# A change to a kernel

A Trainium2 kernel in raw Bass. Each change is traced through the code before it is run; then its result is given, and at the end why.

## The inputs

From the reference program:

~~~python
kernel_name = 'mk_macaron_d1_jaxref_r8_6e96cd'
~~~

The reference program's inputs, by name, type and shape:

~~~text
L0_attn_x: float32 [4, 1024, 256]
L0_attn_WQ: float32 [2048, 256]
L0_attn_bQ: float32 [2048]
L0_attn_WK: float32 [512, 256]
L0_attn_bK: float32 [512]
L0_attn_WV: float32 [512, 256]
L0_attn_bV: float32 [512]
L0_attn_proj: float32 [2048, 256]
L0_ffn_w_gate_router: float32 [8, 256]
L0_ffn_w_gate_proj: float32 [8, 96, 256]
L0_ffn_w_up_proj: float32 [8, 96, 256]
L0_ffn_w_down_proj: float32 [8, 256, 96]
~~~

## The kernel

This version passes the check below. Parts that the changes do not touch are left out, as marked.

~~~python
from contextlib import ExitStack
import numpy as np
import concourse.bass as bass
from concourse import mybir
F32 = mybir.dt.float32
F32R = mybir.dt.float32r
BF16 = mybir.dt.bfloat16
U32 = mybir.dt.uint32
ALU = mybir.AluOpType
ACT = mybir.ActivationFunctionType
AX = mybir.AxisListType
P = 128
B, T, D = 4, 1024, 256
KD = D // P
TILES = B * T // P
E, FE = 8, 96
F = E * FE
FB = F // P
CT = 4
CN = CT * P
CHUNKS = TILES // CT
# ... lines 22 to 30 left out
class Chain:
    def __init__(self, nc, eng, sem, base, spare):
        self.nc, self.eng, self.sem, self.base, self.spare, self.n = nc, eng, sem, base, spare, 0
# ... lines 34 to 41 left out
def load_table(nc, act, warm, function):
    act.wait_ge(warm["set"], 1)
# ... lines 44 to 48 left out
def prep_buffers(sb):
    return {
        "stats": sb("stats", [P, CT, 6]), "mv": sb("mv", [P, CT, 2]), "veps": sb("veps", [P, CT]),
        "rstd": sb("rstd", [P, CT]), "xn": sb("xn", [P, CT, D]),
        "xt_hi": sb("xt_hi", [P, 2, KD, CN], F32R), "xt_lo": sb("xt_lo", [P, 2, KD, CN], F32R),
        "lg_t": sb("lg_t", [2 * E, CN]), "lg": sb("lg", [P, CT, E]),
        "top": sb("top", [P, CT, 8]), "top_i": sb("top_i", [P, CT, 8], U32), "top_f": sb("top_f", [P, CT, 2]),
        "gap": sb("gap", [P, CT]), "th": sb("th", [P, CT]), "spare": sb("spare", [P, 1]),
        "prob": sb("prob", [P, CT, 2]), "one1": sb("one1", [P, CT, E]), "one2": sb("one2", [P, CT, E]),
        "wrep": sb("wrep", [P, CT, P]),
# ... lines 59 to 66 stand in the diff
        self.lg_made, self.lg_t_done, self.lg_tok_made = sem("lg_made"), sem("lg_t_done"), sem("lg_tok_made")
        self.gap_done, self.th_done, self.prob_done = sem("gap_done"), sem("th_done"), sem("prob_done")
        self.one_done, self.wstep, self.wrep_done = sem("one_done"), sem("wstep"), sem("wrep_done")
        self.consts_set = sem("consts_set")
        self.gate_made, self.up_made = sem("gate_made"), sem("up_made")
# ... lines 72 to 81 stand in the diff
        tt, buf = self.nc.gpsimd.tensor_tensor, self.buf
        prob, one1, one2, wrep = (buf[n] for n in ("prob", "one1", "one2", "wrep"))
        steps = 2
        share = [P, CT, E, P // E]
# ... lines 86 to 88 left out
        tt(one1[:, :, :], one1[:, :, :], prob[:, :, 0:1].broadcast_to([P, CT, E]), ALU.mult).then_inc(self.wstep, 1)
        tt(one2[:, :, :], one2[:, :, :], prob[:, :, 1:2].broadcast_to([P, CT, E]), ALU.mult).then_inc(self.wstep, 1)
# ... lines 91 to 93 left out
        tt(wrep[:, :, :].rearrange("p k (e o) -> p k e o", e=E),
           one1[:, :, :].rearrange(once, o=1).broadcast_to(share),
           one2[:, :, :].rearrange(once, o=1).broadcast_to(share), ALU.add).then_inc(self.wrep_done, 1)
    def xt_high(self, act, c, par, k, bank):
        act.wait_ge(self.xt_made, KD * c + k + 1)
        self.nc.scalar.activation(self.buf["xt_hi"][:, par, k, :], bank, ACT.Copy).then_inc(self.xt_hi_done, 1)
    def logits_out(self, act, c, bank):
        act.wait_ge(self.lg_made, c + 1)
        self.nc.scalar.activation(self.buf["lg_t"][:, :], bank[0:2 * E, :], ACT.Copy).then_inc(self.lg_t_done, 1)
    def pair_weights(self, act, c):
        buf, copy = self.buf, self.nc.scalar.activation
        act.wait_ge(self.gap_done, c + 1)
        copy(buf["th"][:, :], buf["gap"][:, :], ACT.Tanh, scale=0.5).then_inc(self.th_done, 1)
        act.wait_ge(self.th_done, c + 1)
        copy(buf["prob"][:, :, 0], buf["th"][:, :], ACT.Copy, bias=0.25, scale=0.25)
        copy(buf["prob"][:, :, 1], buf["th"][:, :], ACT.Copy, bias=0.25, scale=-0.25).then_inc(self.prob_done, 1)
# ... lines 110 to 116 stand in the diff
        chain.settle_first()
# ... lines 118 to 126 stand in the diff
                                                buf["rstd"][:, k:k + 1], ALU.subtract, ALU.mult)
        last.then_inc(self.xn_done, 1)
    def xt_low(self, dve, c, par, k, bank):
        dve.wait_ge(self.xt_hi_done, KD * c + k + 1)
        self.nc.vector.tensor_tensor(self.buf["xt_lo"][:, par, k, :], bank, as_f32(self.buf["xt_hi"][:, par, k, :]),
                                     ALU.subtract).then_inc(self.xt_lo_done, 1)
    def top_two(self, dve, c, bank):
        nc, buf = self.nc, self.buf
# ... lines 135 to 137 left out
        parts = bank[:, 0:CT * 2 * E].rearrange("p (k a e) -> p k e a", a=2, e=E)
# ... lines 139 to 143 left out
        nc.vector.tensor_tensor(buf["gap"][:, :], top[:, :, 0], top[:, :, 1], ALU.subtract).then_inc(self.gap_done, 1)
# ... lines 145 to 148 left out
        chain.link(nc.vector.tensor_copy(buf["top_f"][:, :, :], top_i[:, :, 0:2]))
        chain.settle()
        i8 = self.consts["iota"][:, :].rearrange("p (k e) -> p k e", e=E)
        for r in range(2):
            last = nc.vector.tensor_tensor(buf[f"one{r + 1}"][:, :, :], i8,
                                           buf["top_f"][:, :, r:r + 1].broadcast_to([P, CT, E]), ALU.is_equal)
# ... lines 155 to 161 stand in the diff
    def transpose(self, c, k, bank):
        for t in range(CT):
            last = self.nc.tensor.transpose(bank[:, t * P:(t + 1) * P], self.buf["xn"][:, t, k * P:(k + 1) * P],
                                            self.consts["ident"][:, :])
        last.then_inc(self.xt_made, 1)
    def logits(self, pe, c, par, bank):
        pe.wait_ge(self.xt_lo_done, KD * (c + 1))
# ... lines 169 to 173 left out
    def logits_by_token(self, pe, c, bank, waited=False):
# ... lines 175 to 180 left out
    def product(self, pe, out, block_of, par, waits=()):
        terms = [(k, a, b) for a, b in split_terms("gu_hi", "gu_lo", self.buf["xt_hi"], self.buf["xt_lo"])
                 for k in range(KD)]
        for i, (k, a, b) in enumerate(terms):
            for sem_, value in dict(waits).get(i, ()):
                pe.wait_ge(sem_, value)
            last = self.nc.tensor.matmul(out, self.w[a][:, k, block_of], b[:, par, k, :],
                                         start=i == 0, stop=i == len(terms) - 1)
        return last
    def first_gate(self, pe, bank):
        self.product(pe, bank, slice(0, P), 0).then_inc(self.gate_made, 1)
    def first_up(self, pe, bank):
        self.product(pe, bank, slice(F, F + P), 0).then_inc(self.up_made, 1)
# ... lines 194 to 199 left out
def moe_phase(nc, name, x, consts, w, banks, prep, warm, load=None, store=None, fold=None, after=None):
    put_off = fold is None
    ident, iota = consts["ident"], consts["iota"]
    with ExitStack() as ctx:
        def sb(n, shape, dt=F32):
            return ctx.enter_context(nc.sbuf_tensor(f"{name}_{n}", shape, dt))
        def sem(n):
            return ctx.enter_context(nc.semaphore(f"{name}_{n}"))
# ... lines 208 to 213 left out
        gate_ps = [banks["s"][0][:, i * CN:(i + 1) * CN] for i in range(2)]
        up_ps = [banks["s"][1][:, i * CN:(i + 1) * CN] for i in range(2)]
        wb_ps, dn_ps, misc_ps = banks["q"][0][:, :], [banks["q"][1], banks["q"][2]], banks["q"][3][:, :]
        early_ps = banks["q"][2][:, :]
        halves = [(slice(n * 2 * P, (n + 1) * 2 * P), bank.rearrange("p (k c) -> p k c", k=KD))
                  for n, bank in enumerate(first_transposes_banks(banks))]
        gate_made, up_made, wb_made = prep.gate_made, prep.up_made, sem("wb_made")
# ... lines 221 to 224 left out
        if load is not None:
            raw_gu = sb("raw_gu", [P, KD, 2 * F])
            raw_dn = fold.aw["raw_dn"]
# ... lines 228 to 262 stand in the diff
                        for r in range(1, R):
                            sp.dma_start(repeats[r - 1], load["attn"][n + "_repeats"][r]).then_inc(rep_in[i], 16)
                if store is not None:
                    stores = [(c * CT, CT) for c in range(CHUNKS - 1)] + [(t, 1) for t in range(TILES - CT, TILES)]
                    for t, n in stores:
                        sp.wait_ge(dn_free, t + n + 2)
                        sp.dma_start(store["out"][:, t:t + n, :], x[:, t:t + n, :]).then_inc(store["sem"], 16)
                    sp.wait_ge(store["sem"], 16 * len(stores))
# ... lines 271 to 281 stand in the diff
                total = load["attn"][("wq", "proj")[i]][0]
                flat = total.rearrange("p g d -> p (g d)")
                n = i * (R - 1) + r
                pool.wait_ge(rep_in[i], 16 * (R - 1))
                need(pool, folded, n)
                nc.gpsimd.tensor_tensor(flat, flat, repeats[r], ALU.add).then_inc(folded, 1)
            def add_biases():
                bq = load["attn"]["bq"][0]
                for r in range(1, R):
                    need(pool, bq_folded, r - 1)
                    nc.gpsimd.tensor_tensor(bq[:, 0, :], bq[:, 0, :], bq[:, r, :], ALU.add).then_inc(bq_folded, 1)
            if load is None:
                with pool.Fori(2, CHUNKS) as c:
                    prep.rstd_of(pool, c)
# ... lines 296 to 303 stand in the diff
                        nc.gpsimd.memset(fold.aw["wk"][:, :, D + 1], 0.0).then_inc(wk_ready, 1)
                        add_head_group(0, 0)
                    elif c == 4:
                        add_head_group(0, 1)
                        add_head_group(0, 2)
                    elif c == 5:
# ... lines 310 to 314 left out
            prep.token_weights(pool, CHUNKS - 1, wb_made)
            if load is not None:
                for n in ("proj", "wv", "bv", "bq", "wk", "wq"):
                    fold.part_low(pool, n)
                after.rstd_of(pool, 0)
# ... lines 320 to 332 stand in the diff
                    act.wait_ge(arrived, 16)
                    nc.scalar.activation(high, raw, ACT.Copy).then_inc(whigh, 1)
            def silu(c, fb):
                n = c * FB + fb
                act.wait_ge(gate_made, n + 1)
                need(act, gu_done, n - 1)
                nc.scalar.activation(sg[:, fb % 2, :], gate_ps[fb % 2], ACT.Silu).then_inc(silu_done, 1)
# ... lines 340 to 342 left out
            def chunk(c, par, last, first=False):
# ... lines 344 to 364 left out
                silu(c, 3)
                hi(c, par, 3)
                silu(c, 4)
                if not last:
                    prep.pair_weights(act, c + 1)
                hi(c, par, 4)
# ... lines 371 to 389 stand in the diff
                silu(0, 3)
                prep.logits_out(act, 1, misc_ps)
                hi(0, 0, 2)
                hi(0, 0, 3)
                silu(0, 4)
# ... lines 395 to 406 left out
            if fold is not None:
                fold.act(act)
                for n, (half, bank) in enumerate(halves):
                    act.wait_ge(after.xt_made, n + 1)
                    nc.scalar.activation(xt_hi[:, 1, :, half], bank, ACT.Copy).then_inc(after.xt_hi_done, 1)
                load_table(nc, act, warm, ACT.Exp)
        @block.vector
        def _(dve):
            if load is not None:
                def weight_low(n):
                    _, raw, high, low_part = parts[n]
                    dve.wait_ge(whigh, n + 1)
                    nc.vector.tensor_tensor(low_part, raw, as_f32(high), ALU.subtract).then_inc(wlow, 1)
            def gate_up(c, fb):
                n = c * FB + fb
                dve.wait_ge(silu_done, n + 1)
                dve.wait_ge(up_made, n + 1)
                nc.vector.tensor_tensor(gu[:, fb % 2, :], sg[:, fb % 2, :], up_ps[fb % 2], ALU.mult).then_inc(gu_done, 1)
            def weigh(c, fb):
                n = c * FB + fb
                dve.wait_ge(wb_made, c + 1)
                dve.wait_ge(gu_done, n + 1)
                nc.vector.tensor_tensor(hid[:, fb % 2, :], gu[:, fb % 2, :], wb_ps, ALU.mult).then_inc(hid_done, 1)
            def low(c, par, fb):
                n = c * FB + fb
                dve.wait_ge(hi_done, n + 1)
                nc.vector.tensor_tensor(h_lo[:, par, fb, :], hid[:, fb % 2, :], as_f32(h_hi[:, par, fb, :]),
                                        ALU.subtract).then_inc(lo_done, 1)
            def residual(c, k):
# ... lines 436 to 453 stand in the diff
                    prep.xt_low(dve, c + 1, 1 - par, 1, misc_ps)
                for k in range(CT):
                    if not first and not (put_off and last and k >= CT - KD):
                        residual(c - 1, k)
                    if k == 0:
# ... lines 459 to 472 stand in the diff
                if not last:
                    prep.top_two(dve, c + 1, misc_ps)
                gate_up(c, 4)
                low(c, par, 3)
                weigh(c, 4)
                gate_up(c, 5)
                weigh(c, 5)
# ... lines 480 to 504 stand in the diff
            low(CHUNKS - 1, 1, FB - 1)
            if fold is not None:
                after.statistics(dve, 0)
                after.normalise(dve, 0)
                fold.dve(dve, ident)
# ... lines 510 to 512 left out
            for k in range(CT):
                if fold is not None and k < len(halves):
                    half, bank = halves[k]
                    dve.wait_ge(after.xt_hi_done, k + 1)
                    nc.vector.tensor_tensor(xt_lo[:, 1, :, half], bank, as_f32(xt_hi[:, 1, :, half]),
                                            ALU.subtract).then_inc(after.xt_lo_done, 1)
                residual(CHUNKS - 1, k)
        @block.tensor
        def _(pe):
            def product(*out_block_par_waits):
                return prep.product(pe, *out_block_par_waits)
            def gate(c, par, fb):
                need(pe, silu_done, c * FB + fb - 1)
                product(gate_ps[fb % 2], slice(fb * P, (fb + 1) * P), par).then_inc(gate_made, 1)
            def up(c, par, fb):
                need(pe, gu_done, c * FB + fb - 1)
                product(up_ps[fb % 2], slice(F + fb * P, F + (fb + 1) * P), par).then_inc(up_made, 1)
            def weight(c, par):
                need(pe, hid_done, c * FB)
                prep.weights_by_feature(pe, c, wb_ps).then_inc(wb_made, 1)
            def down(c, par, t):
# ... lines 534 to 540 stand in the diff
                    last = nc.tensor.matmul(dn_ps[t % 2][:, 0:D], a[:, par, fb, t * P:(t + 1) * P], w[b][:, fb, :],
                                            start=i == 0, stop=i == len(terms) - 1)
                last.then_inc(dn_made, 1)
            def hidden(c, par, fb, made=False):
                if not made:
                    gate(c, par, fb)
# ... lines 547 to 550 left out
            def chunk(c, par, first, last):
                hidden(c, par, 0, made=first)
                if first:
                    prep.transposes(pe, c + 1, 0, misc_ps)
                hidden(c, par, 1)
                if first:
                    prep.transposes(pe, c + 1, 1, misc_ps)
                for t in range(CT):
                    if not first and not (put_off and last and t >= CT - KD):
                        down(c - 1, 1 - par, t)
                    if not last and not first and t % (CT // KD) == 0:
                        prep.transposes(pe, c + 1, t // (CT // KD), misc_ps)
                hidden(c, par, 2)
                if not last:
                    prep.logits(pe, c + 1, 1 - par, misc_ps)
                gate(c, par, 3)
                if not last:
                    pe.wait_ge(prep.lg_t_done, c + 2)
                up(c, par, 3)
                if not last:
                    prep.logits_by_token(pe, c + 1, misc_ps, waited=True)
# ... lines 572 to 594 stand in the diff
                gate(0, 0, 3)
                up(0, 0, 3)
                prep.logits(pe, 1, 1, misc_ps)
                gate(0, 0, 4)
                prep.logits_by_token(pe, 1, misc_ps)
                up(0, 0, 4)
# ... lines 601 to 607 left out
            if fold is not None:
                pe.wait_ge(att_in, 16 * 9)
                pe.wait_ge(dn_free, CT * (CHUNKS - 1) + 2)
                fold.pe(pe, [((silu_done, CHUNKS * FB - 1), (gu_done, CHUNKS * FB - 1)),
                             ((silu_done, CHUNKS * FB), (gu_done, CHUNKS * FB))])
                pe.wait_ge(hid_done, CHUNKS * FB)
                pe.wait_ge(after.xn_done, 1)
                for n, bank in enumerate(first_transposes_banks(banks)):
# ... lines 616 to 619 left out
                    last.then_inc(after.xt_made, 1)
# ... lines 621 to 627 left out
class Fold:
    VW = D + 2
    def __init__(self, nc, aw, banks, sb, sem):
        self.nc, self.aw, self.banks = nc, aw, banks
        VW = self.VW
        self.a_hi, self.a_lo = sb("a_hi", [P, KD, D], F32R), sb("a_lo", [P, KD, D], F32R)
        self.b_hi, self.b_lo = sb("b_hi", [P, KD, VW], F32R), sb("b_lo", [P, KD, VW], F32R)
        self.b_f = sb("b_f", [P, KD, VW])
        self.y_bias, self.v_bias = sb("y_bias", [P, KD]), sb("v_bias", [P, D + 1])
        self.made, self.high, self.pad = sem("fold_made"), sem("fold_high"), sem("fold_pad")
        self.parts = {n: (sb(f"{n}_hi", [P, NG, c], F32R), sb(f"{n}_lo", [P, NG, c], F32R))
                      for n, c in (("proj", D), ("bv", 1), ("bq", 1))}
        names = ("wk", "wv", "wq", "proj", "bv", "bq")
        self.diag = sb("fold_diag", [P, D])
        self.row_made, self.row_read = sem("row_made"), sem("row_read")
        self.part_hi, self.part_lo = ({n: sem(f"{n}_{which}_done") for n in names} for which in ("hi", "lo"))
# ... lines 644 to 659 left out
    def part_low(self, pool, n):
        hi, lo = self.parts[n]
        pool.wait_ge(self.part_hi[n], 1)
        self.nc.gpsimd.tensor_tensor(lo[:, :, :], self.raw(n), as_f32(hi[:, :, :]), ALU.subtract).then_inc(self.part_lo[n], 1)
    def pe(self, pe, used):
# ... lines 665 to 669 left out
        def pairs(a, b, stationary):
# ... lines 671 to 675 left out
        group(row_ps, pairs("bq", "wk", lambda x, g: x[:, g, :].broadcast_to([P, P]))).then_inc(self.row_made, 1)
# ... lines 677 to 709 left out
    def dve(self, dve, ident):
        a_ps, _, row_ps, vbias_ps = self.places()
# ... lines 712 to 730 left out
def attention_phase(nc, x, consts, fold, banks, warm, first, prep):
    ident = consts["ident"]
# ... lines 733 to 737 left out
    RS = QT + CT
# ... lines 739 to 752 left out
    with ExitStack() as ctx:
        def sb(n, shape, dt=F32):
            return ctx.enter_context(nc.sbuf_tensor(f"att_{n}", shape, dt))
        def sem(n):
            return ctx.enter_context(nc.semaphore(f"att_{n}"))
        stats, mv = sb("stats", [P, RS, 6]), sb("mv", [P, RS, 2])
        veps, rstd = sb("veps", [P, RS]), sb("rstd", [P, RS])
        xn = sb("xn", [P, 2, D])
# ... lines 761 to 777 left out
        def t_ps(t):
            g = t - AHEAD
            bank = before_ps(g) if g % 2 == 0 else pt_ps[group0(g) % 2] if other_pt(g) else v_ps
# ... lines 781 to 785 left out
        stats_made, stats_done, rstd_done, xn_done = (sem(n) for n in ("stats_made", "stats_done", "rstd_done", "xn_done"))
        pstep = sem("pstep")
        t_made, xt_hi_done, xt_lo_done = sem("t_made"), sem("xt_hi_done"), sem("xt_lo_done")
# ... lines 789 to 798 left out
        def _(pool):
            def rstd_of(t):
                n = t - CT
                pool.wait_ge(stats_done, n + 1)
                nc.gpsimd.tensor_tensor(veps[:, n % RS:n % RS + 1], mv[:, n % RS, 1:2], consts["eps"][:, 0:1],
                                        ALU.add).then_inc(pstep, 1)
                pool.wait_ge(pstep, n + 1)
                need(pool, xn_done, n + 1 - RS)
                nc.gpsimd.tensor_tensor(rstd[:, n % RS:n % RS + 1], veps[:, n % RS:n % RS + 1], consts["mhalf"][:, 0:1],
                                        ALU.pow).then_inc(rstd_done, 1)
            def v_low(t):
                pool.wait_ge(v_hi_done, t + 1)
                nc.gpsimd.tensor_tensor(v_lo[:, t % VR, :], v_f[:, t % 2, 0:D], as_f32(v_hi[:, t % VR, :]),
                                        ALU.subtract).then_inc(v_done, 1)
# ... lines 813 to 824 left out
        def _(act):
            def xt_high(t):
                four, cols = place(t)
                act.wait_ge(t_made, t - CT + 1)
                nc.scalar.activation(xt_hi[four][:, :, cols], t_ps(t).rearrange("p (k c) -> p k c", k=KD),
                                     ACT.Copy).then_inc(xt_hi_done, 1)
# ... lines 831 to 879 left out
        def _(dve):
            def statistics(t):
                n = t - CT
                need(dve, rstd_done, n + 1 - RS)
                nc.vector.bn_stats(stats[:, n % RS, :], x[:, t, :]).then_inc(stats_made, 1)
                dve.wait_ge(stats_made, n + 1)
                nc.vector.bn_aggr(mv[:, n % RS, :], stats[:, n % RS, :]).then_inc(stats_done, 1)
            def normalise(t):
                n = t - CT
                dve.wait_ge(rstd_done, n + 1)
                need(dve, t_made, n - 1)
                nc.vector.tensor_scalar(xn[:, n % 2, :], x[:, t, :], mv[:, n % RS, 0:1], rstd[:, n % RS:n % RS + 1],
                                        ALU.subtract, ALU.mult).then_inc(xn_done, 1)
            def xt_low(t):
                four, cols = place(t)
                dve.wait_ge(xt_hi_done, t - CT + 1)
                nc.vector.tensor_tensor(xt_lo[four][:, :, cols], t_ps(t).rearrange("p (k c) -> p k c", k=KD),
                                        as_f32(xt_hi[four][:, :, cols]), ALU.subtract).then_inc(xt_lo_done, 1)
# ... lines 898 to 904 left out
            def v_value(t):
                dve.wait_ge(v_made, t + 1)
                need(dve, v_done, t - 1)
                nc.vector.tensor_tensor(v_f[:, t % 2, 0:D + 1], v_ps[:, 0:D + 1], v_bias[:, :],
                                        ALU.add).then_inc(v_f_done, 1)
# ... lines 910 to 914 left out
            def exp_bias(g):
# ... lines 916 to 918 left out
                nc.vector.tensor_scalar(bias[:, g % 2:g % 2 + 1], neg_max[:, g % 2:g % 2 + 1], c, c,
                                        ALU.subtract, ALU.add).then_inc(bias_done, 1)
            def pt_low(g, r):
# ... lines 922 to 925 left out
                nc.vector.tensor_tensor(pt_lo[:, blocks, :].rearrange("p k c -> p (k c)"), pt_ps[G % 2][:, 0:k * P],
                                        as_f32(pt_hi[:, blocks, :]).rearrange("p k c -> p (k c)"),
                                        ALU.subtract).then_inc(pt_lo_done, 1)
# ... lines 929 to 931 left out
            def residual(g):
                dve.wait_ge(pv_made, g + 1)
                dve.wait_ge(inv_done, g + 1)
                nc.vector.scalar_tensor_tensor(x[:, g, :], pv_ps, inv[:, g % 2:g % 2 + 1], x[:, g, :],
                                               ALU.mult, ALU.add).then_inc(x_done, 1)
# ... lines 937 to 990 left out
        def _(pe):
# ... lines 992 to 995 left out
            def transposes(t):
                n, g = t - CT, t - AHEAD
                if g % 2 and other_pt(g):
                    need(pe, pt_lo_done, group0(g) - 1)
                elif g % 2:
                    pe.wait_ge(v_f_done, g + 2)
                else:
                    need(pe, exp_done, g - early(g))
                pe.wait_ge(xn_done, n + 1)
                for k in range(KD):
                    last = nc.tensor.transpose(t_ps(t)[:, k * P:(k + 1) * P], xn[:, n % 2, k * P:(k + 1) * P], ident[:, :])
                last.then_inc(t_made, 1)
            def y(p):
                need(pe, exp_done, 2 * p - 1)
                need(pe, xt_lo_done, 2 * p + 2 - CT)
                four, _ = place(2 * p)
                cols = slice(2 * p % CT * P, (2 * p % CT + 2) * P)
                for m in range(KD):
                    pairs = [(a[:, k, m * P:(m + 1) * P], t[four][:, k, cols])
# ... lines 1015 to 1017 left out
            def v(t):
                four, cols = place(t)
                need(pe, v_f_done, t)
                need(pe, xt_lo_done, min((t - 1) // 2 * 2, STEPS - CT))
                pairs = [(a[four][:, k, cols], w[:, k, :])
                         for a, w in split_terms(xt_hi, xt_lo, b_hi, b_lo) for k in range(KD)]
                group(v_ps[:, 0:VW], pairs).then_inc(v_made, 1)
            def scores(g):
# ... lines 1026 to 1031 left out
                for c0 in range(0, n, CN):
                    width = min(CN, max(n - c0, 2 * P))
                    four, _ = place(g - i + c0 // P)
                    pairs = [(a[:, g // 2 % 2, k, here], t[four][:, k, 0:width])
# ... lines 1036 to 1065 left out
            pe.wait_ge(first.xt_lo_done, 1)
            v(0)
            y(0)
            for g in range(STEPS):
# ... lines 1070 to 1081 left out
                if g == 0:
                    pe.wait_ge(first.xt_lo_done, CT // 2)
# ... lines 1084 to 1096 left out
def build(nc, a, out):
    with ExitStack() as ctx:
        def sb(n, shape, dt=F32):
            return ctx.enter_context(nc.sbuf_tensor(n, shape, dt))
        x = sb("x", [P, TILES, D])
        consts = {
            "ident": sb("ident", [P, P]),
            "iota": sb("iota", [P, CT * E]),
            "mhalf": sb("mhalf", [P, CT]),
            "eps": sb("eps", [P, CT]),
# ... lines 1107 to 1109 left out
            "gu_hi": sb("gu_hi", [P, KD, 2 * F], F32R), "gu_lo": sb("gu_lo", [P, KD, 2 * F], F32R),
# ... lines 1111 to 1128 left out
        load = {
# ... lines 1130 to 1135 left out
            "iota": a["iota"], "ident": a["ident"],
            "ident_b": a["ident_b"], "mask_b": a["mask_b"],
        }
        banks = {
            "s": [ctx.enter_context(nc.psum_tensor(f"s{i}", [P, T], F32)) for i in range(2)],
            "q": [ctx.enter_context(nc.psum_tensor(f"q{i}", [P, CN], F32)) for i in range(4)],
        }
# ... lines 1143 to 1153 stand in the diff
        moe_phase(nc, "moe2", x, consts, w, banks, moe2_prep, warm, store={"out": out_t, "sem": sem("stored")})
def kernel(**inputs):
    import concourse.bacc as bacc
    from concourse.bass_utils import run_bass_kernel_spmd
# ... lines 1158 to 1162 left out
    arrays = {
# ... lines 1164 to 1173 left out
        "iota": np.tile(np.arange(E, dtype=np.float32), (P, CT)),
# ... lines 1175 to 1186 left out
~~~

## The check

Each version is built for the chip and then run in the instruction-level simulator with its race detector on. The run must end, and the outputs must be finite and agree with the reference within bounds. A version can fail by a data race, a semaphore race, a deadlock, NaN or inf, wrong values, a read of memory that it has not written, or a refusal by the build. The simulator fills memory that was never written with NaN and refuses most reads of bytes that still belong to an earlier tile.

## Change 1, to the kernel above

~~~diff
--- before.py
+++ after.py
@@ -59,8 +59,10 @@
     }
 class Prep:
     VSTEPS = 7
-    def __init__(self, nc, x, consts, w, buf, sem, x_in=None):
-        self.nc, self.x, self.consts, self.w, self.x_in = nc, x, consts, w, x_in
+    def __init__(self, nc, x, consts, w, buf, sem, x_in=None, tile_in=None):
+        self.nc, self.x, self.consts, self.w, self.x_in, self.tile_in = nc, x, consts, w, x_in, tile_in
+        self.pairs = 0 if tile_in is None else CT // 2 - 1
+        self.opening = 1 if tile_in is None else CT
         self.buf = buf
         self.stats_done, self.rstd_done, self.xn_done = sem("stats_done"), sem("rstd_done"), sem("xn_done")
         self.xt_made, self.xt_hi_done, self.xt_lo_done = sem("xt_made"), sem("xt_hi_done"), sem("xt_lo_done")
@@ -72,10 +74,10 @@
         self.statstep, self.vstep, self.pstep = sem("statstep"), sem("vstep"), sem("pstep")
     def rstd_of(self, pool, c):
         nc, buf = self.nc, self.buf
-        pool.wait_ge(self.stats_done, c + 1)
+        pool.wait_ge(self.stats_done, c + 1 + self.pairs)
         nc.gpsimd.tensor_tensor(buf["veps"][:, :], buf["mv"][:, :, 1], self.consts["eps"][:, :],
                                 ALU.add).then_inc(self.pstep, 1)
-        pool.wait_ge(self.pstep, c + 1)
+        pool.wait_ge(self.pstep, c + 1 + self.pairs)
         nc.gpsimd.tensor_tensor(buf["rstd"][:, :], buf["veps"][:, :], self.consts["mhalf"][:, :],
                                 ALU.pow).then_inc(self.rstd_done, 1)
     def token_weights(self, pool, c, wb_made):
@@ -110,7 +112,7 @@
     def statistics(self, dve, c):
         nc, buf = self.nc, self.buf
         if self.x_in is not None:
-            dve.wait_ge(self.x_in, 16 * (c + 1))
+            dve.wait_ge(self.x_in, 16 * c)
         chain = Chain(nc, dve, self.statstep, CT * c, buf["spare"][:, :])
         for k in range(CT):
             chain.link(nc.vector.bn_stats(buf["stats"][:, k, :], self.x[:, c * CT + k, :]))
@@ -118,9 +120,43 @@
         for k in range(CT):
             last = nc.vector.bn_aggr(buf["mv"][:, k, :], buf["stats"][:, k, :])
         last.then_inc(self.stats_done, 1)
+    def statistics_by_tile(self, dve):
+        vector, buf = self.nc.vector, self.buf
+        for k in range(CT):
+            dve.wait_ge(self.tile_in[k], 16)
+            vector.bn_stats(buf["stats"][:, k, :], self.x[:, k, :]).then_inc(self.statstep, 1)
+            if k % 2:
+                dve.wait_ge(self.statstep, k)
+                vector.bn_aggr(buf["mv"][:, k - 1, :], buf["stats"][:, k - 1, :])
+                dve.wait_ge(self.statstep, k + 1)
+                vector.bn_aggr(buf["mv"][:, k, :], buf["stats"][:, k, :]).then_inc(self.stats_done, 1)
+    def rstd_of_pair(self, pool, h):
+        nc, buf = self.nc, self.buf
+        two = slice(2 * h, 2 * h + 2)
+        pool.wait_ge(self.stats_done, h + 1)
+        nc.gpsimd.tensor_tensor(buf["veps"][:, two], buf["mv"][:, two, 1], self.consts["eps"][:, two],
+                                ALU.add).then_inc(self.pstep, 1)
+        pool.wait_ge(self.pstep, h + 1)
+        nc.gpsimd.tensor_tensor(buf["rstd"][:, two], buf["veps"][:, two], self.consts["mhalf"][:, two],
+                                ALU.pow).then_inc(self.rstd_done, 1)
+    def normalise_by_tile(self, dve):
+        buf = self.buf
+        for k in range(CT):
+            if k % 2 == 0:
+                dve.wait_ge(self.rstd_done, k // 2 + 1)
+            self.nc.vector.tensor_scalar(buf["xn"][:, k, :], self.x[:, k, :], buf["mv"][:, k, 0:1],
+                                         buf["rstd"][:, k:k + 1], ALU.subtract, ALU.mult).then_inc(self.xn_done, 1)
+    def transposes_by_tile(self, pe, banks):
+        for t in range(CT):
+            pe.wait_ge(self.xn_done, t + 1)
+            for k, bank in enumerate(banks):
+                last = self.nc.tensor.transpose(bank[:, t * P:(t + 1) * P], self.buf["xn"][:, t, k * P:(k + 1) * P],
+                                                self.consts["ident"][:, :])
+                if t == CT - 1:
+                    last.then_inc(self.xt_made, 1)
     def normalise(self, dve, c):
         buf = self.buf
-        dve.wait_ge(self.rstd_done, c + 1)
+        dve.wait_ge(self.rstd_done, c + 1 + self.pairs)
         need(dve, self.xt_made, KD * c)
         for k in range(CT):
             last = self.nc.vector.tensor_scalar(buf["xn"][:, k, :], self.x[:, c * CT + k, :], buf["mv"][:, k, 0:1],
@@ -155,7 +191,7 @@
         last.then_inc(self.one_done, 1)
         assert chain.n == self.VSTEPS
     def transposes(self, pe, c, k, bank):
-        pe.wait_ge(self.xn_done, c + 1)
+        pe.wait_ge(self.xn_done, c + self.opening)
         if k > 0:
             pe.wait_ge(self.xt_lo_done, KD * c + k)
         self.transpose(c, k, bank)
@@ -228,35 +264,39 @@
             fold.parts_in((h_hi, h_lo), (xt_hi, xt_lo))
             raw_rt = sb("raw_rt", [P, KD, E])
             x_in = prep.x_in
-            gate_in = [sem(f"gate_in{k}") for k in range(KD)]
-            up_in = [sem(f"up_in{k}") for k in range(KD)]
+            gate_in = [sem("gate0_in"), sem("gates_in")]
+            up_in = [sem("up0_in"), sem("ups_in")]
+            tile_in = prep.tile_in
             rt_in, dn_in, small_in, id_in = sem("rt_in"), sem("dn_in"), sem("small_in"), sem("id_in")
             whigh, wlow = sem("whigh"), sem("wlow")
             att_in, folded, bq_folded, wk_ready, rep_in = sem("att_in"), sem("folded"), sem("bq_folded"), sem("wk_ready"), [sem("wq_rep_in"), sem("proj_rep_in")]
             repeats = [raw_gu[:, :, :].rearrange("p k n -> p (k n)")[:, r * NG * D:(r + 1) * NG * D] for r in range(R - 1)]
             parts = [(rt_in, raw_rt[:, :, :], w["rt"][:, :, 0:E], w["rt"][:, :, E:2 * E])]
-            for arrived, first_column in ((gate_in, 0), (up_in, F)):
-                for k in range(KD):
-                    cols = slice(first_column, first_column + F)
-                    parts.append((arrived[k], raw_gu[:, k, cols], w["gu_hi"][:, k, cols], w["gu_lo"][:, k, cols]))
+            for i, columns in enumerate((slice(0, P), slice(P, F))):
+                for arrived, first_column in ((gate_in[i], 0), (up_in[i], F)):
+                    cols = slice(first_column + columns.start, first_column + columns.stop)
+                    parts.append((arrived, raw_gu[:, :, cols], w["gu_hi"][:, :, cols], w["gu_lo"][:, :, cols]))
             parts.append((dn_in, raw_dn[:, :, :], w["dn_hi"][:, :, :], w["dn_lo"][:, :, :]))
-            GATE_READY, UP_READY = 1 + KD, 1 + 2 * KD
+            GATE0_READY, UP0_READY, GATES_READY, UPS_READY = 2, 3, 4, 5
         if load is not None or store is not None:
             @block.sync
             def _(sp):
                 if load is not None:
-                    for c in range(CHUNKS):
+                    for t in range(CT):
+                        sp.dma_start(x[:, t, :], load["x"][:, t, :]).then_inc(tile_in[t], 16)
+                    sp.dma_start(iota[:, :], load["iota"]).then_inc(small_in, 16)
+                    for c in range(1, CHUNKS):
                         sp.dma_start(x[:, c * CT:(c + 1) * CT, :], load["x"][:, c * CT:(c + 1) * CT, :]).then_inc(x_in, 16)
-                        if c == 0:
-                            sp.dma_start(ident[:, :], load["ident"]).then_inc(id_in, 16)
-                        sp.wait_ge(x_in, 16 * (c + 1))
+                        if c == 1:
+                            sp.dma_start(raw_dn[:, :, :], load["w_down"]).then_inc(dn_in, 16)
+                        sp.wait_ge(x_in, 16 * c)
                     for n in ("ident_b", "mask_b"):
                         sp.dma_start(consts[n][:, :], load[n]).then_inc(att_in, 16)
                     for n in ("wk", "wv", "bq", "bk", "bv", "wq", "proj"):
                         if n == "wq":
-                            sp.wait_ge(wlow, UP_READY + 1)
+                            sp.wait_ge(wlow, UPS_READY + 1)
                         sp.dma_start(load["attn"][n][0], load["attn"][n][1]).then_inc(att_in, 16)
-                    sp.wait_ge(wlow, UP_READY)
+                    sp.wait_ge(wlow, UPS_READY)
                     for i, n in enumerate(("wq", "proj")):
                         if i:
                             sp.wait_ge(folded, R - 1)
@@ -271,11 +311,13 @@
         @block.gpsimd
         def _(pool):
             if load is not None:
+                nc.gpsimd.memset(warm["ones"], 1.0).then_inc(warm["ones_set"], 1)
                 nc.gpsimd.memset(warm["in"], 0.0).then_inc(warm["set"], 1)
                 nc.gpsimd.memset(consts["eps"][:, :], EPS).then_inc(prep.consts_set, 1)
                 nc.gpsimd.memset(consts["mhalf"][:, :], -0.5).then_inc(prep.consts_set, 1)
                 pool.wait_ge(prep.consts_set, 2)
-                prep.rstd_of(pool, 0)
+                for h in range(CT // 2):
+                    prep.rstd_of_pair(pool, h)
                 prep.rstd_of(pool, 1)
                 prep.token_weights(pool, 0, None)
             def add_head_group(i, r):
@@ -296,8 +338,11 @@
                     prep.token_weights(pool, c - 1, wb_made)
             else:
                 for c in range(2, CHUNKS):
-                    prep.rstd_of(pool, c)
+                    if c > 2:
+                        prep.rstd_of(pool, c)
                     prep.token_weights(pool, c - 1, wb_made)
+                    if c == 2:
+                        prep.rstd_of(pool, c)
                     if c == 3:
                         pool.wait_ge(att_in, 16 * 9)
                         nc.gpsimd.tensor_copy(fold.aw["wk"][:, :, D], load["attn"]["bk"][0]).then_inc(wk_ready, 1)
@@ -320,13 +365,12 @@
         @block.scalar
         def _(act):
             if load is not None:
+                act.dma_start(ident[:, :], load["ident"]).then_inc(id_in, 16)
+                act.dma_start(raw_gu[:, :, 0:P], load["w_gate"][:, :, 0:P]).then_inc(gate_in[0], 16)
                 act.dma_start(raw_rt[:, :, :], load["w_router"]).then_inc(rt_in, 16)
-                for k in range(KD):
-                    act.dma_start(raw_gu[:, k, 0:F], load["w_gate"][:, k, :]).then_inc(gate_in[k], 16)
-                for k in range(KD):
-                    act.dma_start(raw_gu[:, k, F:2 * F], load["w_up"][:, k, :]).then_inc(up_in[k], 16)
-                act.dma_start(iota[:, :], load["iota"]).then_inc(small_in, 16)
-                act.dma_start(raw_dn[:, :, :], load["w_down"]).then_inc(dn_in, 16)
+                act.dma_start(raw_gu[:, :, F:F + P], load["w_up"][:, :, 0:P]).then_inc(up_in[0], 16)
+                act.dma_start(raw_gu[:, :, P:F], load["w_gate"][:, :, P:F]).then_inc(gate_in[1], 16)
+                act.dma_start(raw_gu[:, :, F + P:2 * F], load["w_up"][:, :, P:F]).then_inc(up_in[1], 16)
                 load_table(nc, act, warm, ACT.Silu)
                 def weight_high(n):
                     arrived, raw, high, _ = parts[n]
@@ -371,19 +415,19 @@
                 silu(c, 5)
                 hi(c, par, 5)
             if load is not None:
-                for n in range(GATE_READY):
+                for n in range(UP0_READY):
                     weight_high(n)
                 prep.xt_high(act, 0, 0, 0, misc_ps)
                 prep.xt_high(act, 0, 0, 1, banks["q"][0][:, :])
-                for n in range(GATE_READY, UP_READY):
-                    weight_high(n)
+                weight_high(UP0_READY)
                 silu(0, 0)
                 prep.logits_out(act, 0, misc_ps)
-                weight_high(UP_READY)
+                weight_high(GATES_READY)
                 prep.pair_weights(act, 0)
                 silu(0, 1)
+                weight_high(UPS_READY)
+                silu(0, 2)
                 prep.xt_high(act, 1, 1, 0, early_ps)
-                silu(0, 2)
                 hi(0, 0, 0)
                 prep.xt_high(act, 1, 1, 1, misc_ps)
                 hi(0, 0, 1)
@@ -436,18 +480,20 @@
                 dve.wait_ge(dn_made, CT * c + k + 1)
                 nc.vector.tensor_tensor(x[:, c * CT + k, :], dn_ps[k % 2][:, 0:D], x[:, c * CT + k, :],
                                         ALU.add).then_inc(dn_free, 1)
-            def chunk(c, par, first, last):
-                opened = first and load is not None
-                if not opened:
-                    gate_up(c, 0)
+            def chunk(c, par, first, last, late=False):
+                gate_up(c, 0)
                 if not first:
                     low(c - 1, 1 - par, FB - 1)
-                if not first and not last:
+                if late:
+                    prep.statistics(dve, c + 1)
+                elif not first and not last:
                     prep.normalise(dve, c + 1)
-                elif first and not opened:
+                elif first:
                     prep.xt_low(dve, c + 1, 1 - par, 0, misc_ps)
                 weigh(c, 0)
                 gate_up(c, 1)
+                if late:
+                    prep.normalise(dve, c + 1)
                 low(c, par, 0)
                 weigh(c, 1)
                 if first:
@@ -459,14 +505,10 @@
                         low(c, par, 1)
                     if not last and not first and k % (CT // KD) == 0:
                         prep.xt_low(dve, c + 1, 1 - par, k // (CT // KD), misc_ps)
-                if opened:
-                    gate_up(c, 2)
-                    weigh(c, 2)
                 if not (isinstance(c, int) and c + 2 >= CHUNKS):
                     prep.statistics(dve, c + 2)
-                if not opened:
-                    gate_up(c, 2)
-                    weigh(c, 2)
+                gate_up(c, 2)
+                weigh(c, 2)
                 gate_up(c, 3)
                 low(c, par, 2)
                 weigh(c, 3)
@@ -480,25 +522,48 @@
                 low(c, par, 4)
             nc.vector.memset(prep.buf["spare"][:, :], 0.0).then_inc(dn_free, 2)
             if load is not None:
-                prep.statistics(dve, 0)
-                prep.normalise(dve, 0)
-                for n in range(GATE_READY):
+                prep.statistics_by_tile(dve)
+                prep.normalise_by_tile(dve)
+                for n in range(GATE0_READY):
                     weight_low(n)
                 prep.xt_low(dve, 0, 0, 0, misc_ps)
                 prep.xt_low(dve, 0, 0, 1, banks["q"][0][:, :])
+                weight_low(GATE0_READY)
+                weight_low(UP0_READY)
                 prep.statistics(dve, 1)
-                for n in range(GATE_READY, UP_READY):
-                    weight_low(n)
-                prep.normalise(dve, 1)
+                weight_low(GATES_READY)
                 dve.wait_ge(small_in, 16)
                 prep.top_two(dve, 0, misc_ps)
+                gate_up(0, 0)
+                prep.normalise(dve, 1)
+                gate_up(0, 1)
+                weigh(0, 0)
                 prep.xt_low(dve, 1, 1, 0, early_ps)
-                gate_up(0, 0)
-                weight_low(UP_READY)
-            chunk(0, 0, True, False)
-            with dve.Fori(0, (CHUNKS - 4) // 2) as j:
-                chunk(2 * j + 1, 1, False, False)
-                chunk(2 * j + 2, 0, False, False)
+                weigh(0, 1)
+                low(0, 0, 0)
+                gate_up(0, 2)
+                weigh(0, 2)
+                prep.xt_low(dve, 1, 1, 1, misc_ps)
+                low(0, 0, 1)
+                weight_low(UPS_READY)
+                gate_up(0, 3)
+                low(0, 0, 2)
+                weigh(0, 3)
+                prep.top_two(dve, 1, misc_ps)
+                gate_up(0, 4)
+                low(0, 0, 3)
+                weigh(0, 4)
+                gate_up(0, 5)
+                weigh(0, 5)
+                low(0, 0, 4)
+                chunk(1, 1, False, False, late=True)
+                for c in range(2, CHUNKS - 3):
+                    chunk(c, c % 2, False, False)
+            else:
+                chunk(0, 0, True, False)
+                with dve.Fori(0, (CHUNKS - 4) // 2) as j:
+                    chunk(2 * j + 1, 1, False, False)
+                    chunk(2 * j + 2, 0, False, False)
             chunk(CHUNKS - 3, 1, False, False)
             chunk(CHUNKS - 2, 0, False, False)
             chunk(CHUNKS - 1, 1, False, True)
@@ -534,7 +599,7 @@
                 if t == 0:
                     pe.wait_ge(lo_done, FB * (c + 1))
                     if load is not None and isinstance(c, int) and c == 0:
-                        pe.wait_ge(wlow, UP_READY + 1)
+                        pe.wait_ge(wlow, UPS_READY + 1)
                 pe.wait_ge(dn_free, CT * c + t + 1)
                 terms = [(fb, a, b) for fb in range(FB) for a, b in split_terms(h_hi, h_lo, "dn_hi", "dn_lo")]
                 for i, (fb, a, b) in enumerate(terms):
@@ -572,23 +637,26 @@
                 hidden(c, par, 4)
                 hidden(c, par, 5)
             if load is not None:
+                pe.wait_ge(warm["ones_set"], 1)
+                for _ in range(11):
+                    nc.tensor.matmul(up_ps[1], warm["ones"][:, 0:P], warm["ones"], start=True, stop=True)
                 pe.wait_ge(id_in, 16)
-                pe.wait_ge(prep.xn_done, 1)
-                prep.transpose(0, 0, misc_ps)
-                prep.transpose(0, 1, banks["q"][0][:, :])
+                prep.transposes_by_tile(pe, (misc_ps, banks["q"][0][:, :]))
                 product(gate_ps[0], slice(0, P), 0, {
-                    0: [(whigh, GATE_READY), (prep.xt_hi_done, KD)], KD: [(prep.xt_lo_done, KD)],
-                    2 * KD: [(wlow, GATE_READY)]}).then_inc(gate_made, 1)
+                    0: [(whigh, GATE0_READY), (prep.xt_hi_done, 1)], 1: [(prep.xt_hi_done, KD)],
+                    KD: [(prep.xt_lo_done, 1)], KD + 1: [(prep.xt_lo_done, KD)],
+                    2 * KD: [(wlow, GATE0_READY)]}).then_inc(gate_made, 1)
                 prep.logits(pe, 0, 0, misc_ps)
-                product(up_ps[0], slice(F, F + P), 0, {0: [(whigh, UP_READY)],
-                                                       2 * KD: [(wlow, UP_READY)]}).then_inc(up_made, 1)
+                product(up_ps[0], slice(F, F + P), 0, {0: [(whigh, UP0_READY)],
+                                                       2 * KD: [(wlow, UP0_READY)]}).then_inc(up_made, 1)
                 prep.logits_by_token(pe, 0, misc_ps)
-                gate(0, 0, 1)
-                pe.wait_ge(prep.xn_done, 2)
-                prep.transpose(1, 0, early_ps)
-                up(0, 0, 1)
+                product(gate_ps[1], slice(P, 2 * P), 0, {0: [(whigh, GATES_READY)],
+                                                         2 * KD: [(wlow, GATES_READY)]}).then_inc(gate_made, 1)
+                product(up_ps[1], slice(F + P, F + 2 * P), 0, {0: [(whigh, UPS_READY)],
+                                                               2 * KD: [(wlow, UPS_READY)]}).then_inc(up_made, 1)
                 gate(0, 0, 2)
                 up(0, 0, 2)
+                prep.transposes(pe, 1, 0, early_ps)
                 weight(0, 0)
                 pe.wait_ge(prep.gap_done, 1)
                 prep.transpose(1, 1, misc_ps)
@@ -1143,11 +1211,14 @@
         def sem(n):
             return ctx.enter_context(nc.semaphore(n))
         warm_in, warm_out = sb("warm_in", [P, 1]), sb("warm_out", [P, 1])
-        warm = {"in": warm_in[:, :], "out": warm_out[:, :], "set": sem("warm_set")}
+        warm_ones = sb("warm_ones", [P, CN], BF16)
+        warm = {"in": warm_in[:, :], "out": warm_out[:, :], "set": sem("warm_set"), "ones": warm_ones[:, :],
+                "ones_set": sem("ones_set")}
         buf = prep_buffers(sb)
         fold = Fold(nc, aw, banks, sb, sem)
-        moe1_prep, first, moe2_prep = (Prep(nc, x, consts, w, buf, lambda s, n=n: sem(f"{n}_{s}"), x_in)
-                                       for n, x_in in (("prep1", sem("x_in")), ("first", None), ("prep2", None)))
+        tile_in = [sem(f"tile{t}_in") for t in range(CT)]
+        moe1_prep, first, moe2_prep = (Prep(nc, x, consts, w, buf, lambda s, n=n: sem(f"{n}_{s}"), *arrivals)
+                                       for n, arrivals in (("prep1", (sem("x_in"), tile_in)), ("first", ()), ("prep2", ())))
         moe_phase(nc, "moe1", x, consts, w, banks, moe1_prep, warm, load=load, fold=fold, after=first)
         attention_phase(nc, x, consts, fold, banks, warm, first, moe2_prep)
         out_t = out.rearrange("b (n p) d -> p (b n) d", p=P)
~~~

### Trace

1. The hunks in order.
 - `Prep` gains `tile_in`, `pairs` (1 for prep1, otherwise 0) and `opening` (4, otherwise 1).
 - `rstd_of` shifts its waits on `stats_done` and `pstep` by `pairs`.
 - `statistics` waits `x_in` at 16*c.
 - New by-tile and by-pair helpers touch stats, mv, veps, rstd, xn and two banks. `normalise` and `transposes` use shifted waits.
 - Loads: four tile DMAs; w_gate and w_up are split into columns 0:128 and 128:768; ident moves to the ACT queue, iota and w_down to SP.
 - Pool: `ones` memset, pair rstd, and at c == 2 `token_weights` goes before `rstd_of`.
 - ACT, DVE and PE openings are reordered; the DVE loop is unrolled with `late` at chunk 1; 11 warm-up matmuls go into `up_ps[1]`.
 - `build` adds `warm_ones` (1024 B per partition), `ones_set` and four tile semaphores.

2. Do the statistics counters agree? `statistics_by_tile` raises `statstep` to 4. At k=1 it waits 1 then 2, at k=3 it waits 3 then 4, each before the `bn_aggr` that reads that slot. `stats_done` ends at 2. `statistics(1)` starts its chain at base CT*1 = 4, matching, and brings `stats_done` to 3. `rstd_of(1)` waits 1+1+1 = 3. `pstep` gives 1 and 2 for the pairs and 3 for chunk 1, again as waited. The last, c=7, waits 9, which is 2+7. Counts close.

3. Are mv and rstd reused too early? `normalise_by_tile` waits `rstd_done` 1 at k=0 and 2 at k=2. The Pool read of mv into veps precedes that increment through the `pstep` wait, so `statistics(1)` cannot overwrite mv under Pool. `rstd_of(1)` overwrites rstd only after `stats_done` 3, which DVE raises after its normalise instructions; the Trainium skill gives the Vector queue as strict FIFO. `normalise(1)` waits `rstd_done` 3. Ordered in both directions.

4. xn: tiles raise `xn_done` 1 to 4, and PE waits t+1 per tile. `normalise(1)` waits `xt_made` KD = 2, raised by the t=3 transposes of both banks, then gives `xn_done` 5. `transposes(pe, 1, 0, early_ps)` waits 1+4 = 5, and chunk 2 waits 6. `transpose(1, 1, misc_ps)` follows it on PE and inherits the wait. Nothing reads xn early.

5. Could `x_in` be met by a wrong DMA? SP issues chunk c, then waits 16*c before issuing the next, so one is in flight. `statistics(c)` waits 16*c for c from 1. The first four tiles have a semaphore each, and `small_in`, `id_in`, `dn_in` and each gate/up semaphore carry one DMA. The skill's DMA warning about shared semaphores in flight is met.

6. Weight parts: 0 rt, 1 gate0, 2 up0, 3 gates, 4 ups, 5 dn. ACT casts 0,1,2, then 3, 4, 5. DVE lows 0,1, then `weight_low(2)`, `weight_low(3)`, 4, and 5 later. Gate0 waits whigh/wlow 2, up0 waits 3, gate1 waits 4, up1 waits 5. Later gate and up blocks 2 to 5 lie in columns 256:768 of w_gate and w_up, parts 3 and 4, ready in PE order. Does ACT writing `[:, :, P:F]` overlap the PE read of gate0? Columns 128:768 and 0:128 are disjoint in each k row. `raw_gu` is reused by the repeats only after wlow 5; the wq load waits 6, so w_down has been consumed.

7. First gate product: i=0 waits `xt_hi_done` 1 for k=0, i=1 waits 2; i=2 waits `xt_lo_done` 1, i=3 waits 2; i=4 waits wlow 2. The term order from `split_terms` is unprinted, but the removed waits at KD and 2*KD use the same positions.

8. PSUM. Transposes fill q3 and q0. ACT reads q3 after `xt_made` 1, by which time every q3 transpose has ended; PE may still write q0, another bank. Logits enter q3 after `xt_lo_done` 2; `weight(0,0)` enters q0 later on PE, past the same wait. Warm-ups write `up_ps[1]`, with no reader until `up_made` 2, and the real up1 comes later on the same queue with start set. They wait `ones_set`, so the bf16 ones are written; 512 fp32 columns fit one bank.

9. Deadlock in the opening? PE: gate0, logits, up0, by-token, gate1, up1, gate2, up2, transposes(1,0), weight(0), transpose(1,1).
 - DVE part 4 needs ACT cast 4, behind `logits_out(0)`, which needs PE logits; PE got there with wlow 2.
 - `top_two(0)` needs by-token, which needs up0 with wlow 3, already given.
 - ACT `pair_weights(0)` needs gap_done 1; `silu(0,1)` needs gate1 with wlow 4.
 - `up(0,0,2)` needs gu_done 1, from `gate_up(0,0)`. `transposes(1,0)` needs `normalise(1)`, whose rstd Pool computes before `token_weights(0)`.
 - `weigh(0,0)` needs wb_made 1; Pool has one and prob by then. ACT `xt_high(1,1,0)` follows silu(0,2) and feeds DVE's xt_low.
 No cycle up to here.

10. Remainder of chunk 0. `weigh(0,1)`, `low(0,0,0)` needs hi 0, which needs only hid 1. `weigh(0,2)` reuses hid[0] after hi 0 and low 0. ACT `xt_high(1,1,1)` precedes hi 1; DVE `xt_low(1,1,1)` precedes low 1. `silu(0,3)` precedes `logits_out(1)`, which needs PE logits(1) after `xt_lo_done` 4, already issued. hi 3 needs weigh 3, which sits before `top_two(1)` on DVE. up 4 needs gu_done 3. ACT lines 395 to 406 are left out; the printed DVE tail, gate_up 4, low 3, weigh 4, gate_up 5, weigh 5, low 4, equals the former chunk body, so their demands keep their order.

11. Chunk 1 late: `statistics(2)` after low(0,5), `normalise(2)` after gate_up(1,1). Pool does `token_weights(1)` first; it needs top_two(1), pair weights 1 and wb_made 1, none of them dependent on normalise(2). Then `rstd_of(2)` waits `stats_done` 4. DVE `weigh(1,0)`, placed before normalise, needs wb 2 from `token_weights(1)`, now ahead of the rstd. PE transposes for chunk 2 wait `xn_done` 6, and xt_made 4 already holds. `statistics(3)` follows at the end of the k loop; Pool's `rstd_of(3)` waits 5. Unrolled chunks 2, 3, 4 use c % 2 parity, then 5, 6, 7 as before: eight in all. No cycle there.

12. Other users: `first` and prep2 get `()`, so pairs 0 and opening 1 keep their old waits; moe2 keeps gate_up, xt_low, weigh order. New slices on Pool are SBUF only, and the bf16 memset is ordinary. Growth of about 1 KiB and five semaphores is small.

13. The riskiest new access is `normalise(1)` overwriting xn after the tilewise transposes; `need(dve, self.xt_made, KD * c)` closes it, since both increments come from the t=3 transposes. The reordered engine streams show no cycle. What remains is the unprinted ACT tail and Chain body. The forecast is a pass.

Verdict before the run: it passes the check (chance of passing: 85 in 100).

### Result

The version passed the check. It also gave the right result on a Trainium2 chip.

## Why change 1 passed

A near version failed with a data race:

~~~text
RaceCondition: Single-core race (core 0)
WRITE(mv) without proper synchronization with prior op READ(mv) which is Pool instruction #10, but this WRITE is only synchronized with Pool instructions through #4.
Prior Instruction I-98 :  PL TensorTensor wait:S[prep1_stats_done]>=1 out=[dt.float32@veps_set:[[4, 128], [1, 2]]] in=[dt.float32@mv_set+1:[[8, 128], [2, 2]], dt.float32@eps_set:[[4, 128], [1, 2]]] op=AluOpType.add  update:S[prep1_pstep]++1
Current Instruction I-518 : DVE BNStatsAggregate wait:S[prep1_statstep]>=2 out=[dt.float32@mv_set+2:[[8, 128], [1, 2]]] in=[dt.float32@stats_set+6:[[24, 128], [1, 6]]] 
~~~

From that version to this one:

~~~diff
--- before.py
+++ after.py
@@ -126,8 +126,7 @@
             dve.wait_ge(self.tile_in[k], 16)
             vector.bn_stats(buf["stats"][:, k, :], self.x[:, k, :]).then_inc(self.statstep, 1)
-            if k > 0:
+            if k % 2:
                 dve.wait_ge(self.statstep, k)
                 vector.bn_aggr(buf["mv"][:, k - 1, :], buf["stats"][:, k - 1, :])
-            if k % 2:
                 dve.wait_ge(self.statstep, k + 1)
                 vector.bn_aggr(buf["mv"][:, k, :], buf["stats"][:, k, :]).then_inc(self.stats_done, 1)
@@ -542,8 +541,8 @@
                 prep.xt_low(dve, 1, 1, 0, early_ps)
                 weigh(0, 1)
+                low(0, 0, 0)
                 gate_up(0, 2)
-                low(0, 0, 0)
+                weigh(0, 2)
                 prep.xt_low(dve, 1, 1, 1, misc_ps)
-                weigh(0, 2)
                 low(0, 0, 1)
                 weight_low(UPS_READY)
~~~

The place most easily broken was `mv` in the opening, where Pool starts on the first two tiles while the Vector engine still works on the next two. `if k % 2:` keeps it right. The body runs only at k = 1 and k = 3, so slots 0 and 1 are written before `stats_done` reaches 1, slots 2 and 3 before it reaches 2, and none is written again in `statistics_by_tile`. `rstd_of_pair(pool, 0)` reads `mv[:, 0:2, 1]` while only slots 2 and 3 may change.

The near version had `if k > 0:` around the first `bn_aggr`, so at k = 2 slot 1 was aggregated a second time. The message fits this trip: the write carries `prep1_statstep` >= 2 and covers elements 2 and 3 of `mv`, which is slot 1. The Pool read, released by `prep1_stats_done` >= 1, takes elements 1 and 3. Element 3 is shared, and nothing makes the Vector engine wait for Pool there.

The rule, from the code and the message, is that bytes released to another engine by an increment may be rewritten by the engine that released them only after a wait that covers their reader, or a barrier. For `statistics(1)` that wait is `rstd_done` in `normalise_by_tile`, reached through Pool's `pstep` wait.

The trace in hindsight. Step 2 came nearest: its trips, "At k=1 it waits 1 then 2, at k=3 it waits 3 then 4", are the ones that write each slot once. Step 3 closes the later overwrite by `statistics(1)`. Neither says outright that slots 2 and 3 are disjoint from Pool's first pair, and step 13 names `xn` as the riskiest access instead. Steps 7 and 10 touched left-out lines, the order of `split_terms` and the ACT tail; step 13 also leaves the Chain body open. The simulator pass settles these for the check, and the chip run gave the right result.

To carry over. When a whole-chunk computation is split into pieces released one by one to another engine, list the slots written on every trip, and check that no slot already released is written again before a wait on its reader.
